# A change to a kernel

A Trainium2 kernel in raw Bass. Each change is traced through the code before it is run; then its result is given, and at the end why.

## The inputs

From the reference program:

~~~python
kernel_name = 'mk_recurrent_d1_jaxref_r8_3ea9d3'
~~~

The reference program's inputs, by name, type and shape:

~~~text
L0_attn_x: float32 [4, 512, 128]
L0_attn_Wq: float32 [8, 128, 128]
L0_attn_Wk: float32 [8, 128, 128]
L0_attn_Wv: float32 [8, 128, 128]
L0_ffn_ln_g: float32 [128]
L0_ffn_ln_b: float32 [128]
L0_ffn_w_qkv: float32 [3072, 128]
L0_ffn_w_lo: float32 [128, 1024]
L0_ffn_rt_q: float32 [2, 128]
L0_ffn_rt_kv: float32 [2, 128]
L0_ffn_qnorm_g: float32 [2, 128]
L0_ffn_cnorm_g: float32 [2, 128]
L0_ffn_null_kv: float32 [2, 2, 16, 1, 64]
L0_ffn_w_q: float32 [2, 1024, 128]
L0_ffn_w_kv: float32 [2, 2048, 128]
L0_ffn_w_out: float32 [2, 128, 1024]
~~~

## The kernel

This version passes the check below. Parts that the changes do not touch are left out, as marked.

~~~python
from contextlib import ExitStack
import numpy as np
import concourse.bass as bass
from concourse import mybir
P = 128
B, N, D = 4, 512, 128
BLK = N // P
NB = B * BLK
HA = 8
DH = 64
H = 16
PAIRS = H // 2
W = 64
NW = N // W
ON_ACT = (3, 4)
WQ = NW - 1
G = 2
NQ, NKV = 32, 128
NITER = 20
CTX = N - W
KV_W0 = 2
KV_ROWS = (WQ - KV_W0) * B * G
Q_ROWS = WQ * B * G
Q_AT = 64
# ... lines 25 to 28 left out
SCALE = DH**-0.5
UNITS = 4
# ... lines 31 to 39 left out
def shape_constants():
    f = np.float32
    c = {}
    c["ident"] = np.eye(P, dtype=f)
    i = np.arange(P)
    c["causal"] = ((i[:, None] <= i[None, :]) / f(N)).astype(f)
# ... lines 46 to 55 stand in the diff
    own = late == odd
    see = np.where(own, k <= q, k >= q) & ~(~odd & late & (i == 0))
    c["window"] = np.where(see, 0.0, NEG).astype(f)
    rmask = np.zeros((P, CTX), f)
    rinvk = np.ones((P, 1), f)
    half = np.zeros((P, 3), f)
# ... lines 62 to 81 left out
def build(nc, dram, out):
    ctx = ExitStack()
    with ctx:
        def sb(name, shape, dt=F32):
            return ctx.enter_context(nc.sbuf_tensor(name, shape, dt))
        def sem(name):
            return ctx.enter_context(nc.semaphore(name))
# ... lines 89 to 92 left out
        sT = sb("sT", [P, B, N])
        loc = sb("loc", [P, B, N])
        ident = sb("ident", [P, P])
# ... lines 96 to 103 stand in the diff
        rinvk = sb("rinvk", [P, 1])
        half = sb("half", [P, 3])
        eps = sb("eps", [P, 2, NITER])
# ... lines 107 to 122 left out
        RE = sb("RE", [P, CTX])
# ... lines 124 to 129 left out
        qhalf = sb("qhalf", [P, P])
        kvcode = sb("kvcode", [P, 4, KV_ROWS])
        kvcol = sb("kvcol", [P, 2, 4])
        qrow_t = sb("qrow_t", [P, Q_ROWS])
# ... lines 134 to 136 left out
        EARLY = 14848
        early = sb("early", [P, EARLY])
        STAGE = 13824
        stage = sb("stage", [P, STAGE])
        def part(region, at, shape):
            size = int(np.prod(shape))
            names = "abcd"[:len(shape)]
            v = region[:, at:at + size]
            if len(shape) == 1:
                return v, at + size
            spec = f"p ({' '.join(names)}) -> p {' '.join(names)}"
            return v.rearrange(spec, **{n: s for n, s in zip(names, shape)}), at + size
        o = 0
        xnT, o = part(early, o, [B, N])
        xlnT, o = part(early, o, [B, N])
        wqk, o = part(early, o, [PAIRS, 2 * P])
        wv, o = part(early, o, [PAIRS, P])
        bo, o = part(early, o, [PAIRS, D])
        dead_in_b = o
        GA, o = part(early, o, [HA, D])
        wvT, o = part(early, o, [HA, D])
        after_b = o
        assert o <= EARLY, o
        o = 0
        xn = sT[:].rearrange("p b (k d) -> p (b k) d", d=D)
        xh2 = loc[:].rearrange("p b (k d) -> p (b k) d", d=D)
        bv, o = part(stage, o, [PAIRS, D])
        aq, o = part(stage, o, [HA, D])
        ak, o = part(stage, o, [HA, D])
        RTk, o = part(stage, o, [B, KV_ROWS])
        RTq, o = part(stage, o, [WQ * B, Q_ROWS])
# ... lines 168 to 183 left out
        yT, o = part(stage, o, [2, N])
        vN, o = part(stage, o, [2, BLK, D])
        simA, o = part(stage, o, [2, 3, N])
        assert o <= before_routed, o
        end_of_a = o
# ... lines 189 to 208 stand in the diff
        U, o = part(early, o, [WQ, H, NQ])
        assert o <= dead_in_b - PAIRS * D, o
        OHQ, o = part(early, dead_in_b, [NB, P])
        assert o <= after_b, o
        axC, o = part(early, after_b, [H, WQ, NQ])
        pTC, o = part(early, o, [2, 4 * P])
        assert o <= EARLY, o
# ... lines 216 to 240 left out
        ps = ctx.enter_context(nc.psum_tensor("ps", [P, 8, N], F32))
# ... lines 242 to 247 left out
        s_wqk = sem("s_wqk")
# ... lines 249 to 261 left out
        w_in = sem("w_in")
# ... lines 263 to 274 left out
        pv_done = sem("pv_done")
        sT_in = sem("sT_in")
        codes = sem("codes")
# ... lines 278 to 286 stand in the diff
        vS_zero = sem("vS_zero")
        vS_in = sem("vS_in")
        max_in = sem("max_in")
        exp_in = sem("exp_in")
        norm_in = sem("norm_in")
        pT_out = sem("pT_out")
# ... lines 293 to 299 stand in the diff
        ohq_in = sem("ohq_in")
        qsel_out = sem("qsel_out")
        qsel_in = sem("qsel_in")
# ... lines 303 to 352 left out
        A_STEPS = [[(m, m * P, m * P, (m + 1) * P) for m in range(BLK)],
                   [(0, 0, P, N), (2, 3 * P, 3 * P, N)],
                   [(1, 0, 2 * P, N)]]
        block = ctx.enter_context(nc.Block())
# ... lines 357 to 362 stand in the diff
            xv = dram["x"].rearrange("b (k p) d -> p (b k) d", p=P)
            for b in range(B):
                sp.dma_start(x[:, b * BLK:(b + 1) * BLK, :], xv[:, b * BLK:(b + 1) * BLK, :]).then_inc(s_x[b], 16)
            sp.dma_start(aq[:], dram["Wq"].rearrange("h e d -> e h d")).then_inc(s_wa, 16)
            sp.dma_start(ak[:], dram["Wk"].rearrange("h e d -> e h d")).then_inc(s_wa, 16)
            sp.dma_start(ident[:], dram["ident"]).then_inc(s_ident, 16)
            sp.dma_start(bv, dram["bv"]).then_inc(s_wb, 16)
            sp.dma_start(bo, dram["bo"]).then_inc(s_wb, 16)
            sp.dma_start(rtq[:], dram["rt_q"]).then_inc(s_const, 16)
            sp.dma_start(rtk[:], dram["rt_kv"]).then_inc(s_const, 16)
            sp.dma_start(lng[:], dram["ln_g"]).then_inc(s_const, 16)
            sp.dma_start(lnb[:], dram["ln_b"]).then_inc(s_const, 16)
            sp.dma_start(qg[:], dram["qg"]).then_inc(s_const, 16)
            sp.dma_start(cg[:], dram["cg"]).then_inc(s_const, 16)
            sp.dma_start(nkv[:], dram["null"]).then_inc(s_const, 16)
            tiles = [causal, cos, sin, windowf, rmask, rinvk, half, eps, iota, own, fold]
            for name, t in zip(CONSTS[1:], tiles):
                sp.dma_start(t[:], dram[name]).then_inc(s_const, 16)
            sp.dma_start(wvT, dram["WvT"]).then_inc(s_wv, 16)
# ... lines 382 to 387 stand in the diff
                sp.dma_start(ov[:, b * BLK:(b + 1) * BLK, :], res[:, b * BLK:(b + 1) * BLK, :]).then_inc(s_out, 16)
            sp.wait_ge(s_out, 16 * B)
        @block.gpsimd
        def _(pool):
# ... lines 392 to 398 left out
            flat = RTk.rearrange("p b r -> p (b r)")
            for w in range(KV_W0, WQ):
                for g in range(G):
                    at = kv_row(w, g, 0)
                    pool.tensor_copy(flat[:, at:at + (B - 1) * (KV_ROWS + 1) + 1:KV_ROWS + 1],
                                     rtk[:, g:g + 1].broadcast_to([P, B]))
            flat = RTq.rearrange("p c r -> p (c r)")
            for w in range(WQ):
                for g in range(G):
                    at = w * B * Q_ROWS + q_row(w, g, 0)
                    last = pool.tensor_copy(flat[:, at:at + (B - 1) * (Q_ROWS + 1) + 1:Q_ROWS + 1],
                                            rtq[:, g:g + 1].broadcast_to([P, B]))
            pool.drain()
            pool.tensor_copy(identb[:], ident[:]).then_inc(s_rt, 1)
            for i, t in enumerate((nkb, nvb)):
                for hf in range(2):
                    rows = slice(hf * DH, (hf + 1) * DH)
                    pool.drain()
                    for g in range(G):
                        flat = t[rows, g].rearrange("p a b -> p (a b)")
                        last = pool.tensor_copy(flat[:, hf::H + 2], nkv[rows, i, g, :])
            last.then_inc(s_null, 1)
# ... lines 421 to 426 stand in the diff
                pool.tensor_copy(gscr[:], GA[:, h, :]).then_inc(g_loaded, 1)
            head(0)
# ... lines 429 to 443 stand in the diff
                    pool.wait_ge(ax_out, 2 * (u - 1))
                pool.tensor_copy(vS[0:W, u % 2], vB[0:W, u % 2])
                pool.drain()
                pool.tensor_copy(vS[W:P, u % 2, 1:BLK], vB[W:P, u % 2, 0:BLK - 1]).then_inc(vS_in, 1)
                pool.drain()
            def pick_columns(b):
                if b == 0:
                    pool.wait_ge(qcode_in, 1)
                for j in range(BLK):
                    for g in range(G):
                        r = g * B + b
# ... lines 455 to 473 stand in the diff
                col = (k + 1 - KV_W0) * G * B + g * B
                pool.tensor_copy(kvcol[:, k % 2, :].unsqueeze(2), kvcode[:, :, bass.ds(b + col, 1)])
                pool.drain()
                for c in range((k + 3) // 2):
                    rows = min(P, W * (k + 2) - c * P)
                    if rows < P:
# ... lines 480 to 485 left out
            def sequence(g, b, it, before):
# ... lines 487 to 489 left out
                src = qsel[:, g, bass.ds(b, 1), NQ:].rearrange("p o (w q) -> p (o w) q", q=NQ)
# ... lines 491 to 499 left out
            for b in range(B):
                pool.wait_ge(y_ready, b + 1)
                pool.wait_ge(ft_in, 3 * b + 3)
                pool.tensor_tensor(sN[:, b % 2].rearrange("p j n -> p (j n)"),
                                   sN[:, b % 2].rearrange("p j n -> p (j n)"),
                                   yN[:, b % 2].rearrange("p j n -> p (j n)"), ALU.mult).then_inc(sy_ready, 1)
        @block.tensor
        def _(pe):
            def bank(i, n=1):
                return ps[:, i] if n == 1 else ps[:, i:i + n]
            def job(k):
                at_least(pe, prep_in, k - 3)
                return bank(4 + k % 4)
            def product(to, j, lhs, rhs):
                for k in range(4):
                    h = 8 * (j // 2) + 2 * k + j % 2
                    rows = slice(DH * (h % 2), DH * (h % 2 + 1))
# ... lines 517 to 520 left out
            for j in range(2):
                to = job(J_GA + j)
# ... lines 523 to 528 left out
            for j in range(2):
                to = job(J_WV + j)
# ... lines 531 to 533 left out
            for b in range(B):
                to = job(J_XNT + b)
# ... lines 536 to 539 left out
            for b in range(B):
                to = job(J_XLNT + b)
# ... lines 542 to 561 left out
            for b in range(B):
                pe.matmul(bank(b), identb[:], zerob[:], start=True, stop=False)
            def a_y(h, b, jobs=0):
                u = 4 * h + b
# ... lines 566 to 572 stand in the diff
                pe.wait_ge(y_in, u + 1)
                for k in range(BLK):
                    t = pe.matmul(ps[:, 7, k * D:(k + 1) * D], xnT[:, b, k * P:(k + 1) * P],
# ... lines 576 to 600 left out
            def weights(job, prior):
                pe.wait_ge(v_in, prior)
                at_least(pe, w_in, job)
                if job == 0:
                    pe.wait_ge(s_wc, 64)
                if job == W_NULL:
                    pe.wait_ge(s_null, 1)
                    for g in range(G):
                        for p in range(PAIRS):
                            pe.matmul(ps[:, 7, g * H:(g + 1) * H], cq[:, g * PAIRS + p, :], nkb[:, g, p, :],
                                      start=(p == 0), stop=(p == PAIRS - 1))
                        for p in range(PAIRS):
                            t = pe.matmul(ps[0:H, 7, P * (g + 1):P * (g + 2)], nvb[:, g, p, :],
                                          co[:, g * PAIRS + p, :], start=(p == 0), stop=(p == PAIRS - 1))
                elif job < W_NULL:
                    t = product(bank(7), job, cq, ck)
                else:
                    t = product(bank(7), job - W_W2C, cv, co)
# ... lines 619 to 632 stand in the diff
            def head(h, first, last):
                for b in range(UNITS):
# ... lines 635 to 641 stand in the diff
                    elif not first:
# ... lines 643 to 660 stand in the diff
                    elif more:
                        a_v(nh, nb)
                    a_scores(h, b, 2)
                    a_sums(h, b, 1)
                    if jobs and more:
                        weights(jobs[1], prior=4 * h + b + 2)
# ... lines 667 to 698 stand in the diff
                if u > 0:
# ... lines 700 to 708 stand in the diff
                        w = 2 * i + odd
                        if odd or i == 0:
                            keys = kT[rows, :, i, :]
                        else:
                            keys = flat[rows, W * i:W * (i + 4)].rearrange("p (c t) -> p c t", t=W)[:, 0:4:3, :]
                        to = ps[W * odd:W * (odd + 1), 4 + h, i * P:(i + 1) * P]
                        t = pe.matmul(to.rearrange("p (c t) -> p c t", t=W), qT[rows, W * w:W * (w + 1)], keys,
                                      start=False, stop=True, skip_group_check=True)
# ... lines 717 to 731 stand in the diff
                        for h in range(2):
                            rows = slice(DH * h, DH * (h + 1))
                            t = pe.matmul(ps[rows, 6, W * w:W * (w + 1)], (vB if odd else vS)[:, u % 2, i, rows],
                                          pTB[:, BLK * h + i, W * odd:W * (odd + 1)], start=True, stop=True)
                            if w == NW - 1:
                                t.then_inc(ax_out, 1)
            def b_out(u):
                b, p = divmod(u, PAIRS)
# ... lines 740 to 748 stand in the diff
                    pe.wait_ge(roped, NU)
                else:
                    pe.wait_ge(qsel_in, b - 1)
                for j in range(BLK):
# ... lines 753 to 762 stand in the diff
            for u in range(NU):
# ... lines 764 to 783 stand in the diff
                at_least(pe, xt_in, it * 6 + k)
                if k > 0:
                    at_least(pe, oh_in, it * 5 + k)
                n = 1 if k == 0 else (k + 3) // 2
                for c in range(n):
                    rows = P if k == 0 else min(P, W * (k + 2) - c * P)
# ... lines 790 to 794 left out
            def turn(it, k):
                at_least(pe, xn_in, it * 6 + k + 1)
                pe.transpose(ps[:, 4, P:2 * P], XN[:, k, :], ident[:]).then_inc(xt_out, 1)
# ... lines 798 to 856 left out
            def sequence(g, b, it, before):
# ... lines 858 to 866 left out
                else:
                    b_turn_probs(end)
# ... lines 869 to 871 left out
                    mix(pit, 4)
                expand(g, b, it, 3)
# ... lines 874 to 879 stand in the diff
                if before:
                    mix(pit, 5)
# ... lines 882 to 914 left out
            def turn_back(b, early=True, late=True):
                at_least(pe, ft_in, 3 * b)
                if early:
                    for j in range(BLK):
                        to = slice(j * P, (j + 1) * P)
                        t = pe.transpose(ps[:, 4, to], OHQ[:, b * BLK + j, :], ident[:])
                    t.then_inc(ft_out, 1)
                    for j in range(BLK):
                        to = slice(j * P, (j + 1) * P)
                        t = pe.transpose(ps[:, 7, to], sT[:, b, to], ident[:])
                    t.then_inc(ft_out, 1)
                if late:
                    for j in range(BLK):
                        to = slice(j * P, (j + 1) * P)
                        t = pe.transpose(ps[:, 6, to], oT[:, b, j].rearrange("p g s -> p (g s)"), ident[:])
                    t.then_inc(ft_out, 1)
            def spread(b):
                pe.wait_ge(ft_in, 3 * b + 3)
                at_least(pe, y_ready, b)
                for j in range(BLK):
                    to = slice(j * P, (j + 1) * P)
# ... lines 936 to 958 left out
        def _(act):
# ... lines 960 to 964 left out
            def job(k):
                act.wait_ge(prep_out, k + 1)
                return ps[:, 4 + k % 4, :]
            def evacuate(j0, n, to):
                for j in range(n):
                    act.activation(to[:, 4 * j:4 * j + 4, :], job(j0 + j).rearrange("p (a b) -> p a b", b=D),
                                   ACT.Copy).then_inc(prep_in, 1)
            def by_half(to, j):
                at = 8 * (j // 2) + j % 2
# ... lines 974 to 981 left out
            for b in range(B):
                act.activation(xnT[:, b, :], job(J_XNT + b), ACT.Copy).then_inc(prep_in, 1)
# ... lines 984 to 995 left out
            def a_y(h, b):
                act.wait_ge(y_out, 4 * h + b + 1)
                act.activation(yT[:, b % 2, :], ps[:, 7, :], ACT.Copy).then_inc(y_in, 1)
            def a_relu(h, b, s):
                act.wait_ge(sc_out, 3 * (4 * h + b) + s + 1)
                n = (N, 2 * P)[s - 1]
                act.activation(simA[:, b % 2, s, 0:n], ps[:, 4 + s, 0:n], ACT.Relu,
                               scale=1.0 / N).then_inc(relu_in, 1)
            def weights(job):
                act.wait_ge(w_out, job + 1)
                blocks = ps[:, 7, :].rearrange("p (a b) -> p a b", b=D)
                if job == W_NULL:
                    for g in range(G):
                        act.activation(NK[:, g, :], ps[:, 7, g * H:(g + 1) * H], ACT.Copy, scale=qg[:, g:g + 1])
                    t = act.activation(NV[:], ps[0:H, 7, P:P * (1 + G)].rearrange("p (g d) -> p g d", g=G), ACT.Copy)
                else:
                    to, gain, j = (G2, qg, job) if job < W_NULL else (W2C, cg, job - W_W2C)
                    g = j * G // 8
                    t = act.activation(by_half(to, j), blocks, ACT.Copy, scale=gain[:, g:g + 1])
                t.then_inc(w_in, 1)
            a_y(0, 0)
            def head(h, first=False, last=False, steps=False, jobs=None):
# ... lines 1018 to 1033 stand in the diff
            head(0, first=True, steps=True, jobs=0)
            with act.Fori(1, STEP_HEADS) as h:
                head(h, steps=True)
# ... lines 1037 to 1069 stand in the diff
                b_exp(u, 0)
                b_exp(u, 1)
# ... lines 1072 to 1080 stand in the diff
                act.wait_ge(gx_out, it * 6 + k + 1)
                act.activation(XN[:, k, :], ps[:, 4, 0:D], ACT.Copy).then_inc(xn_in, 1)
            def turned(it, k):
                act.wait_ge(xt_out, it * 6 + k + 1)
                act.activation(XT[:, k % 2, :], ps[:, 4, P:2 * P], ACT.Copy).then_inc(xt_in, 1)
            def expanded(g, it, s):
                act.wait_ge(u_out, it * 8 + s + 1)
                act.activation(U[:, :, 2 * s:2 * s + 2, :].rearrange("p w h q -> p h w q"),
                               ps[:, 0, 0:2 * WQ * NQ].rearrange("p (h w q) -> p h w q", h=2, q=NQ),
                               ACT.Copy, scale=cgs[:, g:g + 1]).then_inc(u_act, 1)
# ... lines 1091 to 1097 left out
            def probs_turned(it, w):
# ... lines 1099 to 1101 left out
                act.activation(pTC[0:n, w % 2, :], ps[0:n, 3, :], ACT.Copy).then_inc(cpT_in, 1)
            def mixed(it, w):
                act.wait_ge(cax_out, it * WQ + w + 1)
                act.activation(axC[:, :, w, :], ps[:, 2, :].rearrange("p (h q) -> p h q", q=NQ),
                               ACT.Copy).then_inc(cax_in, 1)
            def projected(g, b, it):
                act.wait_ge(cout_out, it + 1)
                act.activation(oT[:, bass.ds(b, 1), 0, g, NQ:].rearrange("p o s -> p (o s)"), ps[:, 0, 0:NQ], ACT.Copy)
                act.activation(oT[:, bass.ds(b, 1), 1:, g, :].rearrange("p o j s -> p (o j) s"),
                               ps[:, 0, NQ:WQ * NQ].rearrange("p (j s) -> p j s", s=W),
                               ACT.Copy).then_inc(cout_in, 1)
# ... lines 1113 to 1155 left out
            def turned_back(b, parts=(0, 1, 2)):
                for i in parts:
# ... lines 1158 to 1163 left out
                    act.activation(t[:, b % 2], ps[:, k, :].rearrange("p (j n) -> p j n", j=BLK),
                                   ACT.Copy).then_inc(ft_in, 1)
# ... lines 1166 to 1186 left out
        def _(dve):
# ... lines 1188 to 1205 left out
            dve.tensor_scalar(var3[:, 0, :], mv[:, :, 1], 1e-5, None, ALU.add).then_inc(s_var, 1)
# ... lines 1207 to 1218 left out
            dve.tensor_scalar(var3[:, 2, :], tmp3[:, 0, :], 1e-24 / D, 2.0**40, ALU.max, ALU.mult).then_inc(s_var, 1)
# ... lines 1220 to 1245 left out
            def descend(i):
# ... lines 1247 to 1249 left out
                dve.tensor_scalar(RU[:], RS[:], rna[:, 0:1], rm[:, 0:1], ALU.min, ALU.subtract).then_inc(r_u, 1)
# ... lines 1251 to 1258 left out
            def a_diag(h, b):
                dve.wait_ge(sc_out, 3 * (4 * h + b) + 1)
                blocks = lambda t: t.rearrange("p (m n) -> p m n", n=P)
                dve.scalar_tensor_tensor(out=blocks(simA[:, b % 2, 0, :]), in0=blocks(ps[:, 4, :]), scalar=0.0,
                                         in1=causal[:].unsqueeze(1).broadcast_to([P, BLK, P]),
                                         op0=ALU.max, op1=ALU.mult).then_inc(diag_in, 1)
# ... lines 1265 to 1271 left out
            def number():
# ... lines 1273 to 1283 left out
                t.then_inc(codes, 1)
            def sums(b):
                dve.wait_ge(pv_done, b + 1)
                dve.tensor_tensor(sT[:, b, :], ps[:, b, :], xnT[:, b, :], ALU.add).then_inc(sT_in, 1)
# ... lines 1288 to 1307 left out
            head(0, first=True, steps=True)
            with dve.Fori(1, STEP_HEADS) as h:
                head(h, steps=True)
            exponents()
# ... lines 1312 to 1335 stand in the diff
            dve.drain()
            dve.tensor_copy(kvcode[:, 0:3, :], ps[:, 4, 0:3 * KV_ROWS].rearrange("p (c r) -> p c r", c=3))
            dve.tensor_copy(kvcode[0:W, 3, :], ps[0:W, 4, 3 * KV_ROWS:4 * KV_ROWS])
            dve.tensor_copy(qrow_t[:], ps[:, 5, 0:Q_ROWS])
            dve.drain()
            gb = G * B
            dve.tensor_copy(qcode[:, 0, :], qrow_t[:, 0:gb])
# ... lines 1343 to 1349 stand in the diff
            dve.drain()
            dve.tensor_scalar(rcnt[:], rcnt[:], 1.0, 2.0, ALU.add, ALU.mult)
            dve.drain()
            dve.reciprocal(rcnt[:], rcnt[:])
            def b_max(u):
                for h in range(2):
                    dve.wait_ge(sim_out[h], 2 * (u + 1))
                    dve.tensor_reduce(nmB[:, u % 2, BLK * h:BLK * (h + 1)], ps[:, 4 + h].rearrange("p (i n) -> p i n", n=P),
                                      AX.X, ALU.max, negate=True).then_inc(max_in, 1)
            def b_norm(u, h):
                at = slice(BLK * h, BLK * (h + 1))
                dve.wait_ge(exp_in, 2 * u + h + 1)
                dve.reciprocal(riB[:, at], rsB[:, u % 2, at])
                dve.drain()
                dve.tensor_tensor(pB[:, u % 2, at], pB[:, u % 2, at],
                                  riB[:, at].unsqueeze(2).broadcast_to([P, BLK, P]), ALU.mult).then_inc(norm_in, 1)
            dve.wait_ge(pv_done, B)
            def picked(b):
# ... lines 1368 to 1386 stand in the diff
                dve.tensor_scalar(U[:, :, 2 * s:2 * s + 2, :].rearrange("p w h q -> p h w q"),
                                  ps[:, 1, 0:2 * WQ * NQ].rearrange("p (h w q) -> p h w q", h=2, q=NQ),
                                  cgs[:, g:g + 1], None, ALU.mult).then_inc(u_dve, 1)
            def null_logits(it):
# ... lines 1391 to 1397 left out
                dve.tensor_scalar(nsC[:], nsC[:], SCALE, None, ALU.mult).then_inc(null_in, 1)
                dve.drain()
            def maxima(it, w):
# ... lines 1401 to 1409 left out
                dve.tensor_tensor(dnC[:, k, :], nm, null, ALU.subtract).then_inc(cmax_in, 1)
            def norms(it, w):
                n, k = (W if w == 0 else P), w % 3
                dve.wait_ge(cexp_in, it * WQ + w + 1)
                at = slice(4 * w, 4 * w + 4)
# ... lines 1415 to 1418 left out
                dve.tensor_tensor(pC[:, k, :, 0:n], pC[:, k, :, 0:n],
                                  riC[:, at].unsqueeze(2).broadcast_to([P, 4, n]), ALU.mult).then_inc(cnorm_in, 1)
# ... lines 1421 to 1425 left out
            def spread_null(it):
# ... lines 1427 to 1430 left out
                dve.tensor_tensor(pn16[:], pnall[:].unsqueeze(2).broadcast_to([P, WQ * 4, 4]),
                                  own[:, 0:4].unsqueeze(1).broadcast_to([P, WQ * 4, 4]),
                                  ALU.mult).then_inc(pn16_in, 1)
# ... lines 1434 to 1468 left out
            def mean(b):
                dve.wait_ge(fin_out, b + 1)
                at_least(dve, sy_ready, b - 1)
                dve.tensor_tensor(yN[:, b % 2], ps[:, 5, :].rearrange("p (j n) -> p j n", j=BLK),
                                  rcnt[:, :, b:b + 1].broadcast_to([P, BLK, D]), ALU.mult).then_inc(y_ready, 1)
            mean(0)
            null_turned(it)
            for b in range(B):
# ... lines 1477 to 1483 left out
                dve.tensor_tensor(res[:, b * BLK:(b + 1) * BLK, :], eN[:, k], x[:, b * BLK:(b + 1) * BLK, :],
                                  ALU.add).then_inc(res_in, 1)
                if b + 2 == B:
                    mean(b + 1)
def kernel(L0_attn_x, L0_attn_Wq, L0_attn_Wk, L0_attn_Wv, L0_ffn_ln_g, L0_ffn_ln_b, L0_ffn_w_qkv, L0_ffn_w_lo,
# ... lines 1489 to 1495 left out
    rows = lambda w: w.reshape(PAIRS, P, D).transpose(1, 0, 2)
# ... lines 1497 to 1513 left out
    dram = {k[3:]: nc.dram_tensor(k, v.shape, mybir.dt.from_np(v.dtype), kind="ExternalInput").ap()
# ... lines 1515 to 1519 left out
~~~

## The check

Each version is built for the chip and then run in the instruction-level simulator with its race detector on. The run must end, and the outputs must be finite and agree with the reference within bounds. A version can fail by a data race, a semaphore race, a deadlock, NaN or inf, wrong values, a read of memory that it has not written, or a refusal by the build. The simulator fills memory that was never written with NaN and refuses most reads of bytes that still belong to an earlier tile.

## Change 1, to the kernel above

~~~diff
--- before.py
+++ after.py
@@ -46,10 +46,8 @@
     inv = (f(1.0) / np.power(f(10000.0), np.arange(0, DH, 2, dtype=f) / f(DH))).astype(f)
     ang = (np.arange(N, dtype=f)[:, None] * inv[None, :]).astype(f)
     cos, sin = np.cos(ang).astype(f), np.sin(ang).astype(f)
-    by_block = lambda t: t.reshape(BLK, P, -1).transpose(1, 0, 2)
-    both = lambda t: np.stack([by_block(t) * f(SCALE), by_block(t)], 2)
-    c["cos"] = both(np.concatenate([cos, cos], 1))
-    c["sin"] = both(np.concatenate([-sin, sin], 1))
+    c["cos"] = np.tile(cos.T, (P // (DH // 2), 1))
+    c["sin"] = np.tile(sin.T, (P // (DH // 2), 1))
     q, odd = np.arange(P)[:, None] % W, np.arange(P)[:, None] // W == 1
     col = np.arange(BLK * P)[None, :]
     k, i, late = col % W, col // P, col % P // W == 1
@@ -96,8 +94,8 @@
         identb = sb("identb", [P, P], BF16)
         causal = sb("causal", [P, P])
         zerob = sb("zerob", [P, N], BF16)
-        cos = sb("cos", [P, BLK, 2, DH])
-        sin = sb("sin", [P, BLK, 2, DH])
+        cos = sb("cos", [P, N])
+        sin = sb("sin", [P, N])
         windowf = sb("windowf", [P, BLK * P])
         windowb = sb("windowb", [P, BLK * P], BF16)
         rmask = sb("rmask", [P, CTX])
@@ -189,20 +187,19 @@
         o = 0
         pB, o = part(stage, o, [2, NW, P])
         pTB, o = part(stage, o, [NW, P])
-        kT, o = part(stage, o, [2, BLK, W])
-        qT, o = part(stage, o, [N])
         vS, o = part(stage, o, [2, BLK, P])
+        vB, o = part(stage, o, [2, BLK, P])
         assert o <= before_routed, o
         o = routed_weights
-        r1, o = part(stage, o, [2, 2 * BLK, 2, DH])
-        r2, o = part(stage, o, [2, 2 * BLK, 2, DH])
-        rot, o = part(stage, o, [2, BLK, 2 * P])
-        axB, o = part(stage, o, [N])
-        vB, o = part(stage, o, [2, BLK, P])
+        rc, o = part(stage, o, [2, 2, N])
+        rs, o = part(stage, o, [2, 2, N])
+        axB, o = part(stage, STAGE - 2 * N, [2, N])
+        rot, o = part(early, 0, [2, 2, N])
+        qkT, o = part(early, after_b, [2, 2, 2, N])
+        assert o <= EARLY, o
         nmB = sb("nmB", [P, 2, NW])
         rsB = sb("rsB", [P, 2, NW])
         riB = sb("riB", [P, NW])
-        assert o <= STAGE, o
         o = 0
         qsel, o = part(early, o, [G, B, 2 * P])
         pC, o = part(early, o, [3, 4, P])
@@ -278,9 +275,8 @@
         qk_out = sem("qk_out")
         roped = sem("roped")
         rot_in = sem("rot_in")
-        qkT_out = sem("qkT_out")
-        qT_in = sem("qT_in")
-        kT_in = sem("kT_in")
+        qk_placed = [sem("q_placed"), sem("k_placed")]
+        s_wq = sem("s_wq")
         sim_out = [sem("sim_a"), sem("sim_b")]
         vB_out = sem("vB_out")
         vB_in = sem("vB_in")
@@ -293,7 +289,7 @@
         pT_in = sem("pT_in")
         ax_out = sem("ax_out")
         ax_in = sem("ax_in")
-        out_out = sem("out_out")
+        out_done = sem("out_done")
         loc_in = sem("loc_in")
         code_out = sem("code_out")
         qcode_in = sem("qcode_in")
@@ -357,6 +353,9 @@
         J_GA, J_WV, J_XNT, J_XLNT, J_END = 0, 2, 4, 8, 12
         STEP_HEADS = NITER // UNITS
         NU = B * PAIRS
+        NG = NU // 2
+        PLACED = 2 * 2 * 2 * 16
+        LATE = 2 * UNITS
         W_NULL, W_W2C = 2 * UNITS, 2 * UNITS + 1
         @block.sync
         def _(sp):
@@ -382,6 +381,18 @@
             for t, name in ((cq, "cq"), (ck, "ck"), (cv, "cv"), (co, "co")):
                 sp.dma_start(t, dram[name]).then_inc(s_wc, 16)
             sp.dma_start(wqk, dram["wqk"]).then_inc(s_wqk, 16)
+            for s in range(NU):
+                j, qk = divmod(s, 2)
+                if j >= 2:
+                    for h in range(2):
+                        sp.wait_ge(sim_out[h], 4 * (j - 1))
+                for f in range(2):
+                    sp.wait_ge(rot_in, 2 * s + f + 1)
+                    for a in range(2):
+                        for h in range(2):
+                            at, to = W * a + DH // 2 * h, DH * h + DH // 2 * f
+                            sp.dma_start(qkT[to:to + DH // 2, j % 2, qk, a, :],
+                                         rot[at:at + DH // 2, s % 2, f, :]).then_inc(qk_placed[qk], 16)
             ov = out.rearrange("b (k p) d -> p (b k) d", p=P)
             for b in range(B):
                 sp.wait_ge(res_in, b + 1)
@@ -421,6 +432,8 @@
             pool.drain()
             pool.memset(zerob[:], 0.0)
             pool.tensor_copy(windowb[:], windowf[:]).then_inc(s_bf, 1)
+            pool.wait_ge(s_wqk, 16)
+            pool.tensor_scalar(wqk[:, :, 0:P], wqk[:, :, 0:P], SCALE, None, ALU.mult).then_inc(s_wq, 1)
             pool.wait_ge(prep_in, J_GA + 2)
             def head(h):
                 at_least(pool, y_out, 4 * h)
@@ -429,15 +442,18 @@
             head(1)
             with pool.Fori(2, HA) as h:
                 head(h)
-            pool.wait_ge(w_in, W_W2C + 8)
-            def add(u):
-                pool.wait_ge(roped, u + 1)
-                if u >= 2:
-                    pool.wait_ge(qkT_out, u - 1)
-                    pool.wait_ge(norm_in, 2 * (u - 1))
-                pool.tensor_tensor(rot[:, u % 2].rearrange("p a b -> p (a b)"),
-                                   r1[:, u % 2].rearrange("p a b c -> p (a b c)"),
-                                   r2[:, u % 2].rearrange("p a b c -> p (a b c)"), ALU.add).then_inc(rot_in, 1)
+            def add(s):
+                k, qk = s % 2, s % 2
+                pool.wait_ge(sT_in, 2 if s == 0 else B)
+                pool.wait_ge(roped, s + 1)
+                if s >= 2:
+                    pool.wait_ge(qk_placed[qk], PLACED * (s // 2))
+                for f in range(2):
+                    to, a, b = rot[:, k, f, :], rc[:, k, f, :], rs[:, k, 1 - f, :]
+                    if qk == 1:
+                        to = to.rearrange("p (r i t) -> p i r t", r=2, t=W)
+                        a, b = (v.rearrange("p (i r t) -> p i r t", r=2, t=W) for v in (a, b))
+                    pool.tensor_tensor(to, a, b, (ALU.subtract, ALU.add)[f]).then_inc(rot_in, 1)
             def shifted(u):
                 pool.wait_ge(vB_in, u + 1)
                 if u >= 2:
@@ -455,19 +471,20 @@
                         t = pool.tensor_scalar(OHQ[:, b * BLK + j, g * W:(g + 1) * W], iota[:, 0:W],
                                                qcode[:, j, r:r + 1], None, ALU.is_equal)
                 t.then_inc(ohq_in, 1)
+            add(0)
             pool.wait_ge(pv_done, B)
             pool.memset(vS[W:P, :, 0, :], 0.0).then_inc(vS_zero, 1)
             pool.drain()
-            add(0)
             add(1)
             shifted(0)
+            add(2)
             for u in range(NU):
-                if u + 2 < NU:
-                    add(u + 2)
+                if u + 1 < NU:
+                    shifted(u + 1)
+                if u + 3 < NU:
+                    add(u + 3)
                 if u < B:
                     pick_columns(u)
-                if u + 1 < NU:
-                    shifted(u + 1)
             pool.wait_ge(qsel_in, B)
             def onehots(g, b, it, k):
                 at_least(pool, gx_out, it * 6 + k - 1)
@@ -566,7 +583,7 @@
                 pe.wait_ge(g_loaded, h + 1)
                 at_least(pe, v_in, u)
                 if jobs:
-                    pe.wait_ge(w_in, jobs)
+                    pe.wait_ge(w_in, min(jobs, W_W2C + LATE // 2))
                 pe.matmul(bank(7), gscr[:], xnT[:, b, :], start=True, stop=True).then_inc(y_out, 1)
             def a_v(h, b):
                 u = 4 * h + b
@@ -619,14 +636,14 @@
                 t.then_inc(w_out, 1)
             def close(b):
                 pe.matmul(bank(b), identb[:], zerob[:], start=False, stop=True).then_inc(pv_done, 1)
-            def b_project(u):
-                b, p = divmod(u, PAIRS)
-                if u > 0:
-                    pe.wait_ge(roped, u)
-                to = ps[:, 0:2].rearrange("p k (a n) -> p (k a) n", a=2)
-                for k in range(BLK):
-                    t = pe.matmul(to[:, k, :], xlnT[:, b, k * P:(k + 1) * P], wqk[:, p, :],
-                                  start=True, stop=True)
+            def b_project(s):
+                j, qk = divmod(s, 2)
+                b, p = divmod(2 * j, PAIRS)
+                if s > 0:
+                    pe.wait_ge(roped, s)
+                w = wqk[:, p:p + 2, qk * P:(qk + 1) * P].rearrange("p a (h f d) -> p f a h d", h=2, f=2)
+                for f in range(2):
+                    t = pe.matmul(bank(f), w[:, f], xlnT[:, b, :], start=True, stop=True)
                 t.then_inc(qk_out, 1)
             a_y(0, 0)
             a_v(0, 0)
@@ -635,7 +652,7 @@
                     nh, nb = (h, b + 1) if b < UNITS - 1 else (h + 1, 0)
                     more = not (last and b == UNITS - 1)
                     at = 2 * b + (0 if first else W_W2C)
-                    jobs = (at, at + 1) if first or last else ()
+                    jobs = (at, at + 1) if first or (last and b < LATE // 4) else ()
                     a_scores(h, b, 0)
                     if b > 0:
                         a_sums(h, b - 1, 2)
@@ -643,18 +660,15 @@
                         a_sums(h - 1, UNITS - 1, 2)
                     if last and b > 0:
                         close(b - 1)
-                    if jobs and not more:
-                        weights(jobs[0], prior=4 * h + b + 1)
-                        pe.wait_ge(s_wqk, 16)
+                    if not more:
+                        pe.wait_ge(s_wq, 1)
                         pe.wait_ge(sT_in, 2)
                         b_project(0)
                     if more:
-                        a_y(nh, nb, at if jobs and b > 0 else 0 if first else W_NULL + 1)
+                        a_y(nh, nb, at if (first or last) and b > 0 else 0 if first else W_NULL + 1)
                     a_scores(h, b, 1)
                     if more and jobs:
                         a_v(nh, nb)
-                    if jobs and not more:
-                        weights(jobs[1], prior=4 * h + b + 1)
                     a_sums(h, b, 0)
                     if jobs and more:
                         weights(jobs[0], prior=4 * h + b + 2)
@@ -667,32 +681,25 @@
                     if first and b == UNITS - 1:
                         weights(W_NULL, prior=4 * h + b + 2)
             sweep(pe, HA, head)
+            b_project(1)
             a_sums(HA - 1, UNITS - 1, 2)
             close(UNITS - 1)
-            pe.wait_ge(codes, 1)
-            for c in range(4):
-                n = min(P, CTX - c * P)
-                pe.transpose(ps[0:n, 4, c * KV_ROWS:(c + 1) * KV_ROWS], RE[0:KV_ROWS, c * P:c * P + n],
-                             ident[0:KV_ROWS, 0:KV_ROWS])
-            rows = slice(Q_AT, Q_AT + Q_ROWS)
-            pe.transpose(ps[:, 5, 0:Q_ROWS], qhalf[rows, :], ident[rows, rows]).then_inc(code_out, 1)
-            def b_turn(u):
-                pe.wait_ge(rot_in, u + 1)
-                if u >= 2:
-                    pe.wait_ge(pT_in, u - 1)
-                for i in range(2):
-                    for t4 in range(BLK):
-                        t = pe.transpose(ps[:, 2 + i, t4 * P:(t4 + 1) * P], rot[:, u % 2, t4, i * P:(i + 1) * P],
-                                         ident[:])
-                t.then_inc(qkT_out, 1)
+            def code_columns():
+                pe.wait_ge(codes, 1)
+                for c in range(4):
+                    n = min(P, CTX - c * P)
+                    pe.transpose(ps[0:n, 4, c * KV_ROWS:(c + 1) * KV_ROWS], RE[0:KV_ROWS, c * P:c * P + n],
+                                 ident[0:KV_ROWS, 0:KV_ROWS])
+                rows = slice(Q_AT, Q_AT + Q_ROWS)
+                pe.transpose(ps[:, 5, 0:Q_ROWS], qhalf[rows, :], ident[rows, rows]).then_inc(code_out, 1)
             def b_values(u):
                 b, p = divmod(u, PAIRS)
-                if u >= 1:
-                    pe.wait_ge(vB_in, u)
+                if u == 0:
+                    pe.wait_ge(sT_in, B)
                 if u >= 2:
-                    pe.wait_ge(ax_in, u - 1)
+                    pe.wait_ge(pT_in, 2 * (u - 1))
                 for k in range(BLK):
-                    t = pe.matmul(ps[:, 6, k * P:(k + 1) * P], xlnT[:, b, k * P:(k + 1) * P],
+                    t = pe.matmul(ps[:, 2, k * P:(k + 1) * P], xlnT[:, b, k * P:(k + 1) * P],
                                   wv[:, p, :], start=True, stop=True)
                 t.then_inc(vB_out, 1)
             def b_scores(u):
@@ -700,9 +707,11 @@
                     pe.wait_ge(exp_in, 2 * u)
                 for h in range(2):
                     pe.matmul(bank(4 + h), identb[:], windowb[:], start=True, stop=True)
-                pe.wait_ge(qT_in, u + 1)
-                pe.wait_ge(kT_in, u + 1)
-                flat = kT.rearrange("p r i t -> p (r i t)")
+                j, a = divmod(u, 2)
+                for qk in range(2):
+                    pe.wait_ge(qk_placed[qk], PLACED * (j + 1))
+                qT, flat = qkT[:, j % 2, 0, a, :], qkT[:, j % 2, 1, a, :]
+                kT = flat.rearrange("p (r i t) -> p r i t", r=2, t=W)
                 for i in range(BLK):
                     for h, odd in ((0, 0), (1, 1), (0, 1), (1, 0)):
                         rows = slice(DH * h, DH * (h + 1))
@@ -717,15 +726,19 @@
                         if i == BLK - 1:
                             t.then_inc(sim_out[h], 1)
             def b_turn_probs(u):
+                pe.wait_ge(vB_in, min(u + 2, NU))
+                if u > 0:
+                    pe.wait_ge(pT_in, 2 * u)
                 for h in range(2):
                     pe.wait_ge(norm_in, 2 * u + h + 1)
                     for i in range(BLK):
                         t = pe.transpose(ps[:, 2 + h, i * P:(i + 1) * P], pB[:, u % 2, BLK * h + i, :], ident[:])
-                t.then_inc(pT_out, 1)
+                    t.then_inc(pT_out, 1)
             def b_mix(u):
-                pe.wait_ge(pT_in, u + 1)
+                pe.wait_ge(pT_in, 2 * (u + 1))
                 pe.wait_ge(vS_in, u + 1)
-                pe.wait_ge(vB_in, min(u + 2, NU))
+                if u > 0:
+                    pe.wait_ge(ax_in, u)
                 for i in range(BLK):
                     for odd in range(2):
                         w = 2 * i + odd
@@ -740,9 +753,7 @@
                 if p == 0 and b > 0:
                     pe.wait_ge(loc_in, b)
                 pe.wait_ge(ax_in, u + 1)
-                t = pe.matmul(bank(7), bo[:, p, :], axB, start=(p == 0), stop=(p == PAIRS - 1))
-                if p == PAIRS - 1:
-                    t.then_inc(out_out, 1)
+                pe.matmul(bank(7), bo[:, p, :], axB[:, u % 2, :], start=(p == 0), stop=(p == PAIRS - 1)).then_inc(out_done, 1)
             def pick_queries(b):
                 pe.wait_ge(ohq_in, b + 1)
                 if b < 2:
@@ -753,10 +764,14 @@
                     t = pe.matmul(ps[:, b % 2, j * P:(j + 1) * P], xhat[:, b * BLK + j, :],
                                   OHQ[:, b * BLK + j, :], start=True, stop=True)
                 t.then_inc(qsel_out, 1)
-            b_project(1)
+            def late_weights(n):
+                for job in range(W_W2C + LATE // 2 + n, W_W2C + LATE // 2 + n + 2):
+                    weights(job, prior=UNITS * HA)
             b_values(0)
-            pe.wait_ge(sT_in, B)
-            b_turn(0)
+            late_weights(0)
+            code_columns()
+            b_project(2)
+            late_weights(2)
             pe.wait_ge(qcode_in, 1)
             pe.wait_ge(w_in, W_W2C + 8)
             pe.wait_ge(vS_zero, 1)
@@ -764,20 +779,18 @@
                 b_scores(u)
                 if u > 0:
                     b_turn_probs(u - 1)
-                if u + 2 < NU:
-                    b_project(u + 2)
-                else:
+                if u > 1:
+                    b_out(u - 2)
+                if u > 0:
+                    b_mix(u - 1)
+                if u + 1 < NU:
+                    b_values(u + 1)
+                if u + 3 < NU:
+                    b_project(u + 3)
+                elif u + 2 >= NU:
                     at = 2 * (u + 2 - NU)
                     pick_queries(at)
                     pick_queries(at + 1)
-                if u > 0:
-                    b_mix(u - 1)
-                if u + 1 < NU:
-                    b_turn(u + 1)
-                if u > 0:
-                    b_out(u - 1)
-                if u + 1 < NU:
-                    b_values(u + 1)
             end = NU - 1
             pe.wait_ge(exp_in, 2 * NU)
             def gather(b, it, k):
@@ -874,6 +887,7 @@
                 if before:
                     turn_probs(pit, 6)
                 else:
+                    b_out(end - 1)
                     b_mix(end)
                 expand(g, b, it, 4)
                 gather(b, it, 1)
@@ -1018,16 +1032,14 @@
                 for b in range(UNITS):
                     if not (last and b == UNITS - 1):
                         a_y(*((h, b + 1) if b < UNITS - 1 else (h + 1, 0)))
-                    end = last and b == UNITS - 1
-                    if end:
+                    busy = jobs is not None and not (last and b >= LATE // 4)
+                    a_relu(h, b, 1)
+                    if busy:
                         weights(jobs + 2 * b)
-                    a_relu(h, b, 1)
-                    if jobs is not None:
-                        weights(jobs + 2 * b + end)
                     a_relu(h, b, 2)
                     if steps:
                         descend(4 * h + b, first=(first and b == 0))
-                    if jobs is not None and not end:
+                    if busy:
                         weights(jobs + 2 * b + 1)
                 if jobs == 0:
                     weights(W_NULL)
@@ -1037,33 +1049,35 @@
             with act.Fori(STEP_HEADS, HA - 1) as h:
                 head(h)
             head(HA - 1, last=True, jobs=W_W2C)
-            def b_turned(u):
-                act.wait_ge(qkT_out, u + 1)
-                act.activation(qT, ps[:, 2, :], ACT.Copy).then_inc(qT_in, 1)
             def b_exp(u, h):
                 act.wait_ge(max_in, 2 * u + h + 1)
                 if h == 0 and u >= 2:
-                    act.wait_ge(pT_out, u - 1)
+                    act.wait_ge(pT_out, 2 * (u - 1))
                 for i in range(BLK):
                     at = BLK * h + i
                     t = act.activation(pB[:, u % 2, at, :], ps[:, 4 + h, i * P:(i + 1) * P], ACT.Exp,
                                        bias=nmB[:, u % 2, at:at + 1], accum_out=rsB[:, u % 2, at:at + 1])
                 t.then_inc(exp_in, 1)
             def b_probs(u):
-                act.wait_ge(pT_out, u + 1)
-                act.activation(pTB, ps[:, 2:4].rearrange("p k (i n) -> p (k i) n", n=P), ACT.Copy).then_inc(pT_in, 1)
+                for h in range(2):
+                    act.wait_ge(pT_out, 2 * u + h + 1)
+                    act.activation(pTB[:, BLK * h:BLK * (h + 1)], ps[:, 2 + h].rearrange("p (i n) -> p i n", n=P),
+                                   ACT.Copy).then_inc(pT_in, 1)
             def b_mixed(u):
                 act.wait_ge(ax_out, 2 * (u + 1))
-                act.activation(axB, ps[:, 6, :], ACT.Copy).then_inc(ax_in, 1)
+                if u >= 2:
+                    act.wait_ge(out_done, u - 1)
+                act.activation(axB[:, u % 2, :], ps[:, 6, :], ACT.Copy).then_inc(ax_in, 1)
             def b_valued(u):
                 act.wait_ge(vB_out, u + 1)
-                act.activation(vB[:, u % 2], ps[:, 6, :].rearrange("p (k d) -> p k d", d=P), ACT.Copy).then_inc(vB_in, 1)
+                act.activation(vB[:, u % 2], ps[:, 2, :].rearrange("p (k d) -> p k d", d=P), ACT.Copy).then_inc(vB_in, 1)
             def b_local(b):
-                act.wait_ge(out_out, b + 1)
+                act.wait_ge(out_done, PAIRS * (b + 1))
                 act.activation(loc[:, b, :], ps[:, 7, :], ACT.Copy).then_inc(loc_in, 1)
             act.preload_act_table_set("exp_and_others")
             b_valued(0)
-            b_turned(0)
+            for job in range(W_W2C + LATE // 2, W_W2C + LATE):
+                weights(job)
             for u in range(NU):
                 if u > 0:
                     b_probs(u - 1)
@@ -1072,9 +1086,8 @@
                 if u > 0:
                     b_mixed(u - 1)
                 if u + 1 < NU:
-                    b_turned(u + 1)
                     b_valued(u + 1)
-                if u > 0 and u % PAIRS == 0:
+                if u > 1 and u % PAIRS == 1:
                     b_local(u // PAIRS - 1)
             end = NU - 1
             def gathered(it, k):
@@ -1312,24 +1325,17 @@
             with dve.Fori(STEP_HEADS, HA - 1) as h:
                 head(h, picks=True)
             head(HA - 1, last=True)
-            def b_rope(u):
-                k = u % 2
-                dve.wait_ge(qk_out, u + 1)
-                if u >= 2:
-                    dve.wait_ge(rot_in, u - 1)
-                src = ps[:, 0:2].rearrange("p k (a h e) -> p (k a) h e", a=4, e=DH)
-                e2 = DH // 2
-                table = lambda t, lo: t[:].rearrange("p k c e -> p (k c) e")[:, :, lo:lo + e2].unsqueeze(2).broadcast_to(
-                    [P, 2 * BLK, 2, e2])
-                dve.tensor_tensor(r1[:, k], src, cos[:].rearrange("p k c e -> p (k c) e").unsqueeze(2).broadcast_to(
-                    [P, 2 * BLK, 2, DH]), ALU.mult)
-                dve.tensor_tensor(r2[:, k, :, :, 0:e2], src[:, :, :, e2:DH], table(sin, 0), ALU.mult)
-                dve.tensor_tensor(r2[:, k, :, :, e2:DH], src[:, :, :, 0:e2], table(sin, e2), ALU.mult).then_inc(roped, 1)
-            def b_kturned(u):
-                dve.wait_ge(qkT_out, u + 1)
-                dve.tensor_copy(kT, ps[:, 3, :].rearrange("p (i r t) -> p r i t", r=2, t=W)).then_inc(kT_in, 1)
+            def b_rope(s):
+                k = s % 2
+                dve.wait_ge(qk_out, s + 1)
+                if s >= 2:
+                    dve.wait_ge(rot_in, 2 * (s - 1))
+                for to, table in ((rc, cos), (rs, sin)):
+                    t = dve.tensor_tensor(to[:, k], ps[:, 0:2], table[:].unsqueeze(1).broadcast_to([P, 2, N]), ALU.mult)
+                t.then_inc(roped, 1)
             dve.wait_ge(w_in, W_NULL + 1)
             b_rope(0)
+            b_rope(1)
             sums(UNITS - 1)
             dve.wait_ge(code_out, 1)
             dve.memset(kvcode[:, 3], 0.0)
@@ -1343,7 +1349,6 @@
             odd_even = qrow_t[:, gb:].rearrange("p (j o r) -> p j o r", o=2, r=gb)
             dve.tensor_tensor(qcode[:, 1:, :], odd_even[:, :, 0, :], odd_even[:, :, 1, :], ALU.add)
             dve.drain()
-            b_kturned(0)
             dve.tensor_scalar(rcount[:], qcode[:], 0.5, None, ALU.is_gt).then_inc(qcode_in, 1)
             dve.drain()
             dve.tensor_tensor(rcnt[:], rcount[:, :, 0:B], rcount[:, :, B:], ALU.add)
@@ -1368,19 +1373,17 @@
                 dve.wait_ge(qsel_out, b + 1)
                 dve.tensor_copy(qsel[:, :, b, :].rearrange("p g (j s) -> p g j s", s=W),
                                 ps[:, b % 2, :].rearrange("p (j g s) -> p g j s", g=G, s=W)).then_inc(qsel_in, 1)
-            b_rope(1)
+            b_rope(2)
             for u in range(NU):
                 b_max(u)
-                if u + 2 < NU:
-                    b_rope(u + 2)
-                else:
+                b_norm(u, 0)
+                b_norm(u, 1)
+                if u + 3 < NU:
+                    b_rope(u + 3)
+                elif u + 2 >= NU:
                     at = 2 * (u + 2 - NU)
                     picked(at)
                     picked(at + 1)
-                if u + 1 < NU:
-                    b_kturned(u + 1)
-                b_norm(u, 0)
-                b_norm(u, 1)
             dve.memset(pC[:, 0], 0.0)
             def expanded(g, it, s):
                 dve.wait_ge(u_out, it * 8 + s + 1)
~~~

### Trace

1. The diff, in order.
 - cos/sin become [P,N] tables.
 - Stage: kT and qT go, vB moves behind vS, rc/rs start at `routed_weights`, axB gets two slots at `STAGE - 2 * N`. Early: rot at 0, qkT at `after_b`.
 - Semaphores: qk_placed[2], s_wq and out_done replace qkT_out, qT_in, kT_in and out_out.
 - SP: 32 steps of 8 DMAs, rot to qkT.
 - Pool: scales wqk, new `add(s)`, new loop order.
 - PE: `b_project(s)` into banks 0 and 1, late weights, b_values in bank 2, new b_out place, two pT_out per unit.
 - ACT: head jobs, late weights, b_probs by half, b_mixed, b_local.
 - DVE: b_rope(s), norms moved up.

2. Does the rotation still compute the same thing? `w` is `"p a (h f d) -> p f a h d"`, so `w[:, f]` has 2·2·32 = 128 columns and output row 64a+32h+d. The table row is p % 32 = d. f=0 gives lo·cos − hi·sin (`rs[:, k, 1 - f, :]`, subtract); f=1 gives hi·cos + lo·sin. The removed tables held −sin, sin and SCALE on q; Pool now scales `wqk[:, :, 0:P]`, the q half. The DMA moves rows `W * a + DH // 2 * h` to `DH * h + DH // 2 * f`, so row h·64+f·32+d, which is what `rows` in b_scores expects. K is stored (r i t), and `kT = flat.rearrange("p (r i t)...")` reads it so. Values agree.

3. wqk scaling: SP issues the wqk load with no wait ahead of it, Pool waits `s_wqk` 16, and PE waits `s_wq` 1 before b_project(0). Closed.

4. Space. early: 2048+2048+2048+1024+1024 = 8192, plus GA and wvT 2048 gives after_b = 10240; qkT is 4096 words, end 14336 ≤ 14848. stage: pB 2048, pTB 1024, vS 1024, vB 1024 = 5120, the same total as before. The old layout needed routed_weights+7680 ≤ 13824, so rc/rs end by 10240, below axB at 12800. No overlap.

5. Who else holds those bytes? rot is exactly xnT: slot 0 is b=0,1 and slot 1 is b=2,3. add(0) waits `sT_in` 2; each sT_in follows a close(b), which follows the last PE use of that b, and DVE's own read. Later adds wait B. rc/rs take the range r1/r2 had, under the same `w_in` W_NULL+1. axB is written only after ax_out, and PE has waited `w_in` W_W2C+8 before the loop, so late readers of co are finished. vB is written after b_values(0), behind every a_sums on PE. Who owned `after_b` onward in phase A stands in unprinted lines, if anybody; nothing printed claims it before axC.

6. Could a DMA count be met by the wrong DMAs? PLACED = 128 = 8·16. Step s+2 uses the same semaphore, but its DMAs need rot_in from add(s+2), which waits `qk_placed >= PLACED * ((s+2) // 2)`, the full count of step s. Two steps on one semaphore are never in flight together, which answers the Trainium skill's DMA page on sharing a semaphore between flights. The same wait frees rot.

7. qkT reuse: step j=2 waits both sim_out ≥ 4. Each unit adds 2 per h, so 4 means units 0 and 1. For j=15 the value is 56, units 0..27, whose last pair, 26 and 27, used the slot. Correct.

8. Bank 2 alternates values and probabilities. The removed `vB_in` wait raises a question for b_values(1) at u=0: has ACT read values(0)? PE has waited `w_in` W_W2C+8, and ACT runs b_valued(0) before the late weights; the PSUM page gives ScalarE a strict FIFO. For u ≥ 1, turn_probs(u−1) waits vB_in u+1 (values 0..u read) and pT_in 2(u−1); b_values(u+1) waits pT_in 2u. Bank 3 rides on the same pT_in. Nothing overlaps.

9. Bank 6 now has only b_mix, with `ax_in` u. pTB is rewritten by b_probs(u) after b_mixed(u−1) waited ax_out 2u. axB slot u%2: `out_done` u−1 covers b_out(u−2). vB slot: b_valued(u+1) follows b_mixed(u−1), and b_mix(u−1) itself needed vS_in u, so Pool's read is past too.

10. Banks 0 and 1: b_project(0) waits sT_in 2, later ones `roped` s. rc/rs slot: rot_in 2(s−1) means add(s−2) done. b_values(0) waits sT_in B for bank 2. Bank 7: late_weights waits v_in 32 and w_in job; last head has jobs for b=0,1 only on PE (`b < LATE // 4`) and ACT (`busy`), and a_y's cap is W_W2C+4 = 13, the count those jobs reach. Counts match.

11. Deadlock, start: PE b_project(1) needs roped 1; DVE b_rope(0) sits after head(last), whose printed inputs PE already issued. b_rope(1) precedes sums(3) and needs only qk_out 2. Pool add(1) needs sT_in 4, which follows close(3). PE then does b_values(0), late weights (ACT: b_valued(0), then weights), code_columns, b_project(2). DVE's b_rope(2) needs rot_in 2, add(0). No ring.

12. Deadlock, middle u=10: b_scores(10) needs steps 10 and 11; add(11) ran in Pool trip 8 after shifted(9) (vB_in 10, ACT trip 8). SP step 11 needs sim_out 16, units 0..7. b_project(13) needs roped 13, from b_rope(12) in DVE trip 9, needing rot_in 22, add(10), Pool trip 7. b_local(0) runs at u=9 after PE's b_out(7) in that trip; b_out(8) at u=10 waits it. All look back.

13. Last trips: b_project ends at u=28 (s=31); u=29 does neither; u=30,31 pick. qsel covers rot, but picked(0) follows pick_queries(0), behind b_scores(30)'s wait for qk_placed 2048 on both semaphores, so DMAs are finished. b_out(30) now stands before b_mix(31), with ax_in 31 from ACT's loop; b_mixed(31) needs out_done 30, b_out(29). The final b_out(31), b_probs(31) and b_mixed(31) calls lie in unprinted lines.

14. Probabilities by half: `pT_out` 2u+1 lets ACT read bank 2 while PE fills bank 3; different banks. b_exp(u) waits 2(u−1), both halves of unit u−2. nmB and rsB are protected since b_norm(u−2) precedes b_max(u) on DVE.

15. Operand legality: Pool touches SBUF only; `ps[:, 0:2]` is the single PSUM input of each rope op; the stationary has three free dims, 128 columns; each output is one bank; DMAs are SBUF to SBUF. Nothing illegal is visible.

16. Riskiest new access: SP's write to qkT over a slot PE may read, closed by `sp.wait_ge(sim_out[h], 4 * (j - 1))`. Remaining doubt is the unprinted owner of early past after_b and unprinted phase C waits. The forecast is a pass.

Verdict before the run: it passes the check (chance of passing: 82 in 100).

### Result

The version was refused by the build.

~~~text
AssertionError: matmul: the stationary operand (lhsT) lowers to [[14848, 128], [256, 2], [64, 2], [1, 32]], which must be a [K, M] pattern with exactly one free dimension (got 4 dims including the partition dim); slice or rearrange lhsT so its free dims merge (the compiler back end: "RHS AP can only have one free dimension")
  line 683, in _: sweep(pe, HA, head)
  line 340, in sweep: body(n - 1, False, True)
  line 666, in head: b_project(0)
  line 646, in b_project: t = pe.matmul(bank(f), w[:, f], xlnT[:, b, :], start=True, stop=True)
~~~

## Trying a fix

The build refuses the `lhsT` of `b_project(0)`. Its pattern holds the partition dim `[14848, 128]` and three free dims: `a` steps 256 between the two pairs, `h` steps 64, `d` runs 32 words. `wqk` is stored per pair as (qk h f d), so fixing `f` leaves gaps that cannot merge. The change's rearranged `w` set this off; step 15 counted the three dims and called them legal. One repair is to make the 128 columns one run, ordered (a h d). Splitting into runs of 32 would quadruple the matmuls. The load can place them instead: row p+qk of each pair of rows, half f. Then the q half is the even rows, so Pool's scaling and the count on `s_wqk` must follow. The other printed stationaries have one free dim.

~~~diff
--- before.py
+++ after.py
@@ -381,5 +381,11 @@
             for t, name in ((cq, "cq"), (ck, "ck"), (cv, "cv"), (co, "co")):
                 sp.dma_start(t, dram[name]).then_inc(s_wc, 16)
-            sp.dma_start(wqk, dram["wqk"]).then_inc(s_wqk, 16)
+            for qk in range(2):
+                for f in range(2):
+                    for a in range(2):
+                        for h in range(2):
+                            to, at = f * P + a * W + h * (DH // 2), qk * P + h * DH + f * (DH // 2)
+                            sp.dma_start(wqk[:, qk:PAIRS:2, to:to + DH // 2],
+                                         dram["wqk"][:, a:PAIRS:2, at:at + DH // 2]).then_inc(s_wqk, 16)
             for s in range(NU):
                 j, qk = divmod(s, 2)
@@ -433,6 +439,6 @@
             pool.memset(zerob[:], 0.0)
             pool.tensor_copy(windowb[:], windowf[:]).then_inc(s_bf, 1)
-            pool.wait_ge(s_wqk, 16)
-            pool.tensor_scalar(wqk[:, :, 0:P], wqk[:, :, 0:P], SCALE, None, ALU.mult).then_inc(s_wq, 1)
+            pool.wait_ge(s_wqk, 16 * 16)
+            pool.tensor_scalar(wqk[:, 0:PAIRS:2, :], wqk[:, 0:PAIRS:2, :], SCALE, None, ALU.mult).then_inc(s_wq, 1)
             pool.wait_ge(prep_in, J_GA + 2)
             def head(h):
@@ -642,5 +648,5 @@
                 if s > 0:
                     pe.wait_ge(roped, s)
-                w = wqk[:, p:p + 2, qk * P:(qk + 1) * P].rearrange("p a (h f d) -> p f a h d", h=2, f=2)
+                w = wqk[:, p + qk, :].rearrange("p (f n) -> p f n", f=2)
                 for f in range(2):
                     t = pe.matmul(bank(f), w[:, f], xlnT[:, b, :], start=True, stop=True)
~~~

`w[:, f]` is now 128 adjacent words, and `p` is even, so p+qk names the right row. The sixteen loads write disjoint pieces that fill all 2048 words, and Pool waits for all 256 increments before it scales. Each side of a load has three dims. The risks are the shape of `dram["wqk"]`, likely that of the tile, an unprinted reader of the old layout, and a later fault in the large rest of the change. A pass is more likely than not. Chance of passing: 70 in 100.

The patched version failed with a data race.

~~~text
RaceCondition: Serialization hazard (Pool instruction with Q7 core 4 writing SBUF partitions 64-79 then Pool instruction with Q7 core 0 writing SBUF partitions 64-79): the earlier instruction is Pool instruction #55 and engine Pool is only synchronized with Pool instructions through #53 when the current instruction issues; two Q7 cores both reading, or both writing, the same 16 SBUF partitions at the same time can corrupt data and hang the Pool engine (seen on trn2 hardware). Make the Pool engine wait for the earlier instruction's completion before it issues the current one.
Earlier instruction:
I-563 :  PL TensorTensor out=[dt.float32@early_set+512:[[14848, 128], [1, 512]]] in=[dt.float32@stage_set+6144:[[13824, 128], [1, 512]], dt.float32@stage_set+7680:[[13824, 128], [1, 512]]] op=AluOpType.add  update:S[rot_in]++1
Current instruction:
[cut]
~~~

### A second try, on top of the first

The stationary's refusal is gone: the build ends, and a race that it hid shows. The current instruction is cut from the message, but the earlier one, I-563, is printed: it writes `early` at 512, which is `rot` slot 0, f=1, the last instruction of `add(0)`. There core 4 holds partitions 64-79. The next Pool compute is `pool.memset(vS[W:P, :, 0, :], 0.0)`; its operand starts at partition 64, so core 0 holds 64-79. The change moved `add(0)` in front of that memset, and `pool.wait_ge(pv_done, B)` counts PE work only. One repair is to let Pool finish before the memset. A drain there does so, as `shifted` does between its halves, and keeps the early `add(0)`. `shifted` drains before and after its own upper half, and `pick_columns` uses all partitions.

~~~diff
--- before.py
+++ after.py
@@ -480,4 +480,5 @@
             add(0)
             pool.wait_ge(pv_done, B)
+            pool.drain()
             pool.memset(vS[W:P, :, 0, :], 0.0).then_inc(vS_zero, 1)
             pool.drain()
~~~

The drain makes Pool's earlier instructions complete before the memset issues, so #54 and #55 are both covered; the existing drain after it covers `add(1)`. It waits on no other engine, so it adds no ring, and no count changes. The risk is another fault later in the run: the main loop, the unprinted owner of bytes past `after_b`, or phase C's unprinted waits. A pass is more likely than not. Chance of passing: 70 in 100.

The patched version passed the check.

The run confirms the patched version as a whole: the load in pieces and the drain pass together, and the guess that `dram["wqk"]` likely has the tile's shape held; it was not run on a chip. No run tested the load's layout alone for values. The patch cures both faults. It gives up the single `wqk` load, now sixteen, and Pool must finish `add(0)` before the memset. No further place shows.

## Why change 1 failed

The builder's message states the rule: the stationary operand may have one free dim. Before the change an `xlnT` slice with one free dim was stationary and `wqk[:, p, :]` was moving, so the rule did not apply to `wqk` in `b_project`.

The refusal hid a second fault. A Pool instruction's cores are counted from its operand's start partition, and, as the Trainium skill's GPSIMD page says, consecutive Pool instructions are no barrier between cores. Earlier the memset came before `add(0)`, and the Pool copies in front of it had raised `g_loaded`, which PE waited for before the work that led to `pv_done`. That wait does not cover `add(0)`. The race message names only the earlier instruction; the memset as the later one is read from the code, and the pass with one drain in front of it bears that out.

On a chip. The build refuses this version, so no program exists and nothing reaches a chip.

The trace in hindsight. Step 15 went wrong: "the stationary has three free dims, 128 columns", then "Nothing illegal is visible". It noted exactly the property that the build rejects and assumed that a column count of 128 was enough. Step 2 likewise counted "2·2·32 = 128 columns" and did not take the strides.

The strides follow from the printed `part(early, o, [PAIRS, 2 * P])` and the rearrange. The rule itself comes from the message. The diff also swapped operand roles, which called for a fresh legality check.

The trace also missed the second fault. Step 1 lists Pool's "new loop order", and steps 5 and 11 follow the adds' waits on other engines, but no step compares neighbouring Pool instructions with different start partitions. That move of `add(0)` stands in the printed diff. Step 16 named a different access as the riskiest. The space and count arguments for the rest of the change met no objection when the patched version ran.

To carry over. When a change makes a rearranged or sliced view the stationary operand of a matmul, write its free dims as step and count pairs and check that they merge into one; a total of 128 columns does not show it.
